# Vector engine: software pipelining of the gate multiply and skip add in the gates-and-output phase

A Trainium2 kernel in raw Bass, reviewed for correctness before it was run.

## The reference

~~~python
import numpy as np
import jax
import jax.numpy as jnp
def _softmax(x, axis=-1):
    return jax.nn.softmax(x, axis=axis)
def _gelu(x):
    return jax.nn.gelu(x, approximate=True)
def _silu(x):
    return jax.nn.silu(x)
def _sigmoid(x):
    return jax.nn.sigmoid(x)
def _layernorm(x, axis=-1, eps=1e-05):
    m = jnp.mean(x, axis=axis, keepdims=True)
    v = jnp.var(x, axis=axis, keepdims=True)
    return (x - m) / jnp.sqrt(v + eps)
def _scatter_add(tgt, idx, src, axis=0):
    return tgt.at[idx].add(src)
def _segment_sum(src, seg, n):
    return jax.ops.segment_sum(src, seg, n)
kernel_name = 'mk_sandwich_d1_jaxref_r4_b998a3'
def setup_inputs(seed: int=0):
    np.random.seed(seed)
    _w = jnp.asarray
    def _L0_attn_setup():
        import jax, jax.numpy as jnp
        import numpy as np
        B, S, DM, DI, H = (2, 512, 256, 512, 32)
        HD = DI // H
        G = 32
        def _forward(x, in_proj_W, in_proj_b, conv_w, conv_b, dyn_W, dyn_b, dt_c, selB_W, selC_W, seldt_W, beta_W, beta_b, rg_W, rg_b, ug_W, ug_b, Q_W, out_W, D, rms_w, gn_w, gn_b):
            b, s, _ = x.shape
            residual = x
            xn = x * jax.lax.rsqrt(jnp.mean(x * x, -1, keepdims=True) + 1e-06) * rms_w
            proj = xn @ in_proj_W.T + in_proj_b
            z = proj[..., :DI]
            K = proj[..., DI:3 * DI].reshape(b, s, DI, 2)
            V = proj[..., 3 * DI:]
            vc = jax.lax.conv_general_dilated(V.transpose(0, 2, 1), conv_w[:, None, :], (1,), [(3, 0)], feature_group_count=DI, dimension_numbers=('NCH', 'OIH', 'NCH'))
            u = jax.nn.silu(vc + conv_b[None, :, None]).transpose(0, 2, 1)
            dyn = u @ dyn_W.T + dyn_b
            alpha = jax.nn.softplus(dyn[..., :H])
            omega = dyn[..., H:2 * H] + dyn[..., 2 * H:3 * H]
            rope = 1.0 / 10000.0 ** (jnp.arange(H, dtype=jnp.float32) / H)
            omega = omega + jnp.arange(s, dtype=jnp.float32)[None, :, None] * rope
            dt = jax.nn.softplus(dt_c) / (alpha + jnp.abs(omega) + 0.0001)
            dt = dt + jax.nn.softplus(u @ seldt_W.T)
            sel_B = (u @ selB_W.T).reshape(b, s, H, 1, 2)
            sel_C = (u @ selC_W.T).reshape(b, s, H, 1, 2)
            Kh = K.reshape(b, s, H, HD, 2) * sel_B
            a = 0.5 * dt * alpha
            w = 0.5 * dt * omega
            det = (1.0 + a) ** 2 + w * w
            lam2 = ((1.0 - a) ** 2 + w * w) / det
            r_gate = jax.nn.sigmoid(u @ rg_W.T + rg_b)
            vp = jnp.sqrt(jnp.clip(1.0 - lam2 ** r_gate, 1e-06))
            u_gate = jax.nn.sigmoid(u @ ug_W.T + ug_b)
            Vg = u.reshape(b, s, H, HD) * (vp * u_gate)[..., None]
            Q = (u @ Q_W.T).reshape(b, s, H, HD, 2) * sel_C
            beta = jax.nn.sigmoid(u @ beta_W.T + beta_b)
            A11 = (1.0 - a * a - w * w) / det
            A12 = 2.0 * w / det
            def step(Sc, inp):
                a11, a12, bt, k, v = inp
                S0, S1 = (Sc[..., 0], Sc[..., 1])
                r0 = a11[..., None] * S0 + a12[..., None] * S1
                r1 = -a12[..., None] * S0 + a11[..., None] * S1
                Sr = jnp.stack([r0, r1], -1)
                err = v - jnp.sum(k * Sr, -1)
                Sn = Sr + bt[..., None, None] * err[..., None] * k
                return (Sn, Sn)
            xs = (jnp.swapaxes(A11, 0, 1), jnp.swapaxes(A12, 0, 1), jnp.swapaxes(beta, 0, 1), jnp.swapaxes(Kh, 0, 1), jnp.swapaxes(Vg, 0, 1))
            S0 = jnp.zeros((b, H, HD, 2), x.dtype)
            _, Y = jax.lax.scan(step, S0, xs)
            Y = jnp.moveaxis(Y, 0, 1)
            y = jnp.sum(Q * Y, -1).reshape(b, s, DI)
            yg = y.transpose(0, 2, 1).reshape(b, G, DI // G, s)
            mu = jnp.mean(yg, (2, 3), keepdims=True)
            var = jnp.var(yg, (2, 3), keepdims=True)
            yg = (yg - mu) * jax.lax.rsqrt(var + 1e-05)
            y = (yg.reshape(b, DI, s) * gn_w[None, :, None] + gn_b[None, :, None]).transpose(0, 2, 1)
            y = y * jax.nn.silu(z)
            y = y + D * u
            return residual + y @ out_W.T
        key = jax.random.key(seed)
        ks = list(jax.random.split(key, 12))
        r = lambda k, shp, std: jax.random.normal(k, shp, jnp.float32) * std
        sel_std = 1.0 / float(np.sqrt(DI))
        return dict(x=jax.random.normal(ks[0], (B, S, DM), jnp.float32), in_proj_W=r(ks[1], (4 * DI, DM), 0.02), in_proj_b=jnp.zeros((4 * DI,), jnp.float32), conv_w=r(ks[2], (DI, 4), 0.3), conv_b=jnp.zeros((DI,), jnp.float32), dyn_W=r(ks[3], (3 * H, DI), 0.02), dyn_b=jnp.zeros((3 * H,), jnp.float32), dt_c=jnp.full((H,), 0.5, jnp.float32), selB_W=r(ks[4], (2 * H, DI), sel_std), selC_W=r(ks[5], (2 * H, DI), sel_std), seldt_W=r(ks[6], (H, DI), sel_std), beta_W=r(ks[7], (H, DI), sel_std), beta_b=jnp.zeros((H,), jnp.float32), rg_W=r(ks[8], (H, DI), sel_std), rg_b=jnp.ones((H,), jnp.float32), ug_W=r(ks[9], (H, DI), sel_std), ug_b=jnp.full((H,), -1.0, jnp.float32), Q_W=jnp.repeat(jnp.eye(DI, dtype=jnp.float32), 2, axis=0), out_W=r(ks[10], (DM, DI), 0.02), D=jnp.zeros((DI,), jnp.float32), rms_w=jnp.ones((DM,), jnp.float32), gn_w=jnp.ones((DI,), jnp.float32), gn_b=jnp.zeros((DI,), jnp.float32))
    _L0_attn_in = _L0_attn_setup()
    def _L0_ffn_setup():
        import jax, jax.numpy as jnp
        import numpy as np
        B, T, D, F_FF, E, K = (8, 512, 256, 1024, 8, 2)
        key = jax.random.key(seed)
        ks = jax.random.split(key, 6)
        s = 1.0 / np.sqrt(D)
        return {'x': jax.random.normal(ks[0], (B, T, D), jnp.float32), 'Wr': jax.random.normal(ks[1], (D, E), jnp.float32) * s, 'W1': jax.random.normal(ks[2], (E, D, F_FF), jnp.float32) * s, 'b1': jax.random.normal(ks[3], (E, F_FF), jnp.float32) * 0.01, 'W2': jax.random.normal(ks[4], (E, F_FF, D), jnp.float32) * (1.0 / np.sqrt(F_FF)), 'b2': jax.random.normal(ks[5], (E, D), jnp.float32) * 0.01}
    _L0_ffn_in = _L0_ffn_setup()
    _d = {'L0_attn_x': _L0_attn_in['x'], 'L0_attn_in_proj_W': _L0_attn_in['in_proj_W'], 'L0_attn_in_proj_b': _L0_attn_in['in_proj_b'], 'L0_attn_conv_w': _L0_attn_in['conv_w'], 'L0_attn_conv_b': _L0_attn_in['conv_b'], 'L0_attn_dyn_W': _L0_attn_in['dyn_W'], 'L0_attn_dyn_b': _L0_attn_in['dyn_b'], 'L0_attn_dt_c': _L0_attn_in['dt_c'], 'L0_attn_selB_W': _L0_attn_in['selB_W'], 'L0_attn_selC_W': _L0_attn_in['selC_W'], 'L0_attn_seldt_W': _L0_attn_in['seldt_W'], 'L0_attn_beta_W': _L0_attn_in['beta_W'], 'L0_attn_beta_b': _L0_attn_in['beta_b'], 'L0_attn_rg_W': _L0_attn_in['rg_W'], 'L0_attn_rg_b': _L0_attn_in['rg_b'], 'L0_attn_ug_W': _L0_attn_in['ug_W'], 'L0_attn_ug_b': _L0_attn_in['ug_b'], 'L0_attn_Q_W': _L0_attn_in['Q_W'], 'L0_attn_out_W': _L0_attn_in['out_W'], 'L0_attn_D': _L0_attn_in['D'], 'L0_attn_rms_w': _L0_attn_in['rms_w'], 'L0_attn_gn_w': _L0_attn_in['gn_w'], 'L0_attn_gn_b': _L0_attn_in['gn_b'], 'L0_ffn_Wr': _L0_ffn_in['Wr'], 'L0_ffn_W1': _L0_ffn_in['W1'], 'L0_ffn_b1': _L0_ffn_in['b1'], 'L0_ffn_W2': _L0_ffn_in['W2'], 'L0_ffn_b2': _L0_ffn_in['b2']}
    _x0 = _d['L0_attn_x']
    _d['L0_attn_x'] = jax.random.normal(jax.random.fold_in(jax.random.key(seed), 1), (2, 2048, 256), dtype=_x0.dtype)
    del _x0
    return _d
def reference(L0_attn_x, L0_attn_in_proj_W, L0_attn_in_proj_b, L0_attn_conv_w, L0_attn_conv_b, L0_attn_dyn_W, L0_attn_dyn_b, L0_attn_dt_c, L0_attn_selB_W, L0_attn_selC_W, L0_attn_seldt_W, L0_attn_beta_W, L0_attn_beta_b, L0_attn_rg_W, L0_attn_rg_b, L0_attn_ug_W, L0_attn_ug_b, L0_attn_Q_W, L0_attn_out_W, L0_attn_D, L0_attn_rms_w, L0_attn_gn_w, L0_attn_gn_b, L0_ffn_Wr, L0_ffn_W1, L0_ffn_b1, L0_ffn_W2, L0_ffn_b2):
    def _L0_attn_ref(x, in_proj_W, in_proj_b, conv_w, conv_b, dyn_W, dyn_b, dt_c, selB_W, selC_W, seldt_W, beta_W, beta_b, rg_W, rg_b, ug_W, ug_b, Q_W, out_W, D, rms_w, gn_w, gn_b):
        import jax, jax.numpy as jnp
        import numpy as np
        B, S, DM, DI, H = (2, 512, 256, 512, 32)
        HD = DI // H
        G = 32
        def _forward(x, in_proj_W, in_proj_b, conv_w, conv_b, dyn_W, dyn_b, dt_c, selB_W, selC_W, seldt_W, beta_W, beta_b, rg_W, rg_b, ug_W, ug_b, Q_W, out_W, D, rms_w, gn_w, gn_b):
            b, s, _ = x.shape
            residual = x
            xn = x * jax.lax.rsqrt(jnp.mean(x * x, -1, keepdims=True) + 1e-06) * rms_w
            proj = xn @ in_proj_W.T + in_proj_b
            z = proj[..., :DI]
            K = proj[..., DI:3 * DI].reshape(b, s, DI, 2)
            V = proj[..., 3 * DI:]
            vc = jax.lax.conv_general_dilated(V.transpose(0, 2, 1), conv_w[:, None, :], (1,), [(3, 0)], feature_group_count=DI, dimension_numbers=('NCH', 'OIH', 'NCH'))
            u = jax.nn.silu(vc + conv_b[None, :, None]).transpose(0, 2, 1)
            dyn = u @ dyn_W.T + dyn_b
            alpha = jax.nn.softplus(dyn[..., :H])
            omega = dyn[..., H:2 * H] + dyn[..., 2 * H:3 * H]
            rope = 1.0 / 10000.0 ** (jnp.arange(H, dtype=jnp.float32) / H)
            omega = omega + jnp.arange(s, dtype=jnp.float32)[None, :, None] * rope
            dt = jax.nn.softplus(dt_c) / (alpha + jnp.abs(omega) + 0.0001)
            dt = dt + jax.nn.softplus(u @ seldt_W.T)
            sel_B = (u @ selB_W.T).reshape(b, s, H, 1, 2)
            sel_C = (u @ selC_W.T).reshape(b, s, H, 1, 2)
            Kh = K.reshape(b, s, H, HD, 2) * sel_B
            a = 0.5 * dt * alpha
            w = 0.5 * dt * omega
            det = (1.0 + a) ** 2 + w * w
            lam2 = ((1.0 - a) ** 2 + w * w) / det
            r_gate = jax.nn.sigmoid(u @ rg_W.T + rg_b)
            vp = jnp.sqrt(jnp.clip(1.0 - lam2 ** r_gate, 1e-06))
            u_gate = jax.nn.sigmoid(u @ ug_W.T + ug_b)
            Vg = u.reshape(b, s, H, HD) * (vp * u_gate)[..., None]
            Q = (u @ Q_W.T).reshape(b, s, H, HD, 2) * sel_C
            beta = jax.nn.sigmoid(u @ beta_W.T + beta_b)
            A11 = (1.0 - a * a - w * w) / det
            A12 = 2.0 * w / det
            def step(Sc, inp):
                a11, a12, bt, k, v = inp
                S0, S1 = (Sc[..., 0], Sc[..., 1])
                r0 = a11[..., None] * S0 + a12[..., None] * S1
                r1 = -a12[..., None] * S0 + a11[..., None] * S1
                Sr = jnp.stack([r0, r1], -1)
                err = v - jnp.sum(k * Sr, -1)
                Sn = Sr + bt[..., None, None] * err[..., None] * k
                return (Sn, Sn)
            xs = (jnp.swapaxes(A11, 0, 1), jnp.swapaxes(A12, 0, 1), jnp.swapaxes(beta, 0, 1), jnp.swapaxes(Kh, 0, 1), jnp.swapaxes(Vg, 0, 1))
            S0 = jnp.zeros((b, H, HD, 2), x.dtype)
            _, Y = jax.lax.scan(step, S0, xs)
            Y = jnp.moveaxis(Y, 0, 1)
            y = jnp.sum(Q * Y, -1).reshape(b, s, DI)
            yg = y.transpose(0, 2, 1).reshape(b, G, DI // G, s)
            mu = jnp.mean(yg, (2, 3), keepdims=True)
            var = jnp.var(yg, (2, 3), keepdims=True)
            yg = (yg - mu) * jax.lax.rsqrt(var + 1e-05)
            y = (yg.reshape(b, DI, s) * gn_w[None, :, None] + gn_b[None, :, None]).transpose(0, 2, 1)
            y = y * jax.nn.silu(z)
            y = y + D * u
            return residual + y @ out_W.T
        return _forward(x, in_proj_W, in_proj_b, conv_w, conv_b, dyn_W, dyn_b, dt_c, selB_W, selC_W, seldt_W, beta_W, beta_b, rg_W, rg_b, ug_W, ug_b, Q_W, out_W, D, rms_w, gn_w, gn_b)
    def _L0_ffn_ref(x, Wr, W1, b1, W2, b2):
        import jax, jax.numpy as jnp
        import numpy as np
        B, T, D, F_FF, E, K = (8, 512, 256, 1024, 8, 2)
        pooled = x.mean(axis=1)
        logits = pooled @ Wr
        top_scores, top_idx = jax.lax.top_k(logits, K)
        weights = jax.nn.softmax(top_scores, axis=-1)
        W1s, b1s = (W1[top_idx], b1[top_idx])
        W2s, b2s = (W2[top_idx], b2[top_idx])
        h = jnp.einsum('btd,bkdf->bktf', x, W1s) + b1s[:, :, None, :]
        h = jax.nn.gelu(h, approximate=False)
        y = jnp.einsum('bktf,bkfd->bktd', h, W2s) + b2s[:, :, None, :]
        out = jnp.einsum('bk,bktd->btd', weights, y)
        return out
    x = L0_attn_x
    x = x + _layernorm(_L0_attn_ref(_layernorm(x, axis=-1), L0_attn_in_proj_W, L0_attn_in_proj_b, L0_attn_conv_w, L0_attn_conv_b, L0_attn_dyn_W, L0_attn_dyn_b, L0_attn_dt_c, L0_attn_selB_W, L0_attn_selC_W, L0_attn_seldt_W, L0_attn_beta_W, L0_attn_beta_b, L0_attn_rg_W, L0_attn_rg_b, L0_attn_ug_W, L0_attn_ug_b, L0_attn_Q_W, L0_attn_out_W, L0_attn_D, L0_attn_rms_w, L0_attn_gn_w, L0_attn_gn_b), axis=-1)
    x = x + _layernorm(_L0_ffn_ref(_layernorm(x, axis=-1), L0_ffn_Wr, L0_ffn_W1, L0_ffn_b1, L0_ffn_W2, L0_ffn_b2), axis=-1)
    return x
_drawn_inputs = setup_inputs
def setup_inputs(seed=0):
    import zlib
    import numpy as np
    out = dict(_drawn_inputs(seed))
    spreads = {'L0_attn_in_proj_b': (0.0, 0.1),
     'L0_attn_conv_b': (0.0, 0.1),
     'L0_attn_dyn_b': (0.0, 0.1),
     'L0_attn_dt_c': (0.5, 0.2),
     'L0_attn_beta_b': (0.0, 0.1),
     'L0_attn_rg_b': (1.0, 0.2),
     'L0_attn_ug_b': (-1.0, 0.2),
     'L0_attn_D': (0.0, 0.1),
     'L0_attn_rms_w': (1.0, 0.2),
     'L0_attn_gn_w': (1.0, 0.2),
     'L0_attn_gn_b': (0.0, 0.1)}
    factors = {}
    for name, (base, spread) in spreads.items():
        noise = np.random.default_rng([zlib.crc32(name.encode()), seed]).standard_normal(out[name].shape)
        drawn = base * np.exp(spread * noise) if base else spread * noise
        out[name] = jnp.asarray(drawn.astype(out[name].dtype))
    for name, factor in factors.items():
        out[name] = (out[name] * factor).astype(out[name].dtype)
    return out
~~~

## The kernel before

This version passed the check below.

Parts that the change does not touch are left out, as marked.

~~~python
from contextlib import ExitStack
import concourse.bass as bass
from concourse import mybir
F32 = mybir.dt.float32
U32 = mybir.dt.uint32
ALU = mybir.AluOpType
ACT = mybir.ActivationFunctionType
AX = mybir.AxisListType
P = 128
B, S, DM, DI, H, HD = 2, 2048, 256, 512, 32, 16
L = S // P
KM, KI = DM // P, DI // P
NCH = S // 512
NSM = 11
E, FF = 8, 1024
FT = FF // P
NV = KI * NCH
NF = NCH * 2 * FT
KR1, KR2, WR = 3, 5, 4
UNITS = [14 + 9 * i // 4 for i in range(L + 1)]
C_CW, C_CB, C_BV, C_BZ, C_D, C_GW, C_GB, C_RMS = 0, 16, 20, 24, 28, 32, 36, 40
NCOL = 42
def build(nc, x, wv, wz, wk, wq, wsm, wo, cols, bk_row, bsm_row, dtc_row, rope, ident_d, group_d,
          wr, w1, b1, w2, b2, out):
    with ExitStack() as ctx:
        def sb(name, shape, dt=F32):
            return ctx.enter_context(nc.sbuf_tensor(name, shape, dt))
        def sem(name):
            return ctx.enter_context(nc.semaphore(name))
# ... lines 30 to 35 left out
        coef = sb("coef", [P, 11 * 512])
        work = sb("work", [P, 7680])
        col = sb("col", [P, NCOL])
        bk_s = sb("bk_s", [1, 2 * DI])
        bsm_s = sb("bsm_s", [P, NSM * H])
# ... lines 41 to 49 left out
        kap_d = nc.dram_tensor("kap_d", (L, P, 2 * DI), F32).ap()
        x1_d = nc.dram_tensor("x1_d", (P, L, DM), F32).ap()
        ps = ctx.enter_context(nc.psum_tensor("ps", [P, 8, 512], F32))
        def k_ring(slot):
            return kz[:, slot * 1024:(slot + 1) * 1024].rearrange("p (i n) -> p i n", i=2)
        def k1(i):
            return k_ring(i % KR1)
        def k2_slot(j):
            return (0, 2, 1, 3, 4)[j % KR2]
        def k2(j):
            return k_ring(k2_slot(j))
        y_tok = kz[:, 5120:13312].rearrange("p (j n) -> p j n", j=L)
        hid = kz[:, 3072:5120]
        x2T = kz[:, 5120:9216].rearrange("p (k t) -> p k t", k=KM)
# ... lines 64 to 67 left out
        VB = 19 * P
        vbuf = [work[:, i * VB:(i + 1) * VB].rearrange("p (j c) -> p j c", c=P) for i in range(2)]
        sall = coef[:].rearrange("p (q j h) -> p q j h", q=NSM, j=L)
        sall_j = coef[:].rearrange("p (q j h) -> p j q h", q=NSM, j=L)
        uT3 = uT[:].rearrange("p (g t) -> p g t", g=KI)
        x_in = uT[:, 0:L * DM].rearrange("p (j d) -> p j d", j=L)
        x_c = uT[:, L * DM:2 * L * DM].rearrange("p (j d) -> p j d", j=L)
# ... lines 75 to 81 left out
        G_, H_, RHO, CV, CVS = 0, 4, 8, 9, 10
        PSt = work[:, 0:3072].rearrange("p (a c n) -> p a c n", a=2, c=3)
        tmp = work[:, 3072:7680]
        mt = work[:, 0:3072].rearrange("p (c o g i) -> p c o g i", o=2, g=KI, i=3)
        st6 = small[:, 0:96].rearrange("p (j s) -> p j s", s=6)
        mv = small[:, 96:128].rearrange("p (j s) -> p j s", s=2)
        mean1, rs1 = small[:, 128:144], small[:, 144:160]
        t0, t1, t2 = small[:, 160:176], small[:, 176:192], small[:, 192:208]
        gst6 = small[:, 208:304].rearrange("p (g n s) -> p g n s", g=KI, n=NCH)
        gmv = small[:, 304:312].rearrange("p (g s) -> p g s", s=2)
        gq = small[:, 312:320].rearrange("p (g s) -> p g s", s=2)
# ... lines 93 to 155 left out
        sz_ready = sem("sz_ready")
        y2_ready = sem("y2_ready")
        o_ready = sem("o_ready")
        o_used = sem("o_used")
# ... lines 160 to 179 left out
        act_chain = sem("act_chain")
        def szb(i):
            return work[:, (i % 2) * 512:(i % 2 + 1) * 512]
        def y2(n):
            return work[:, 2048 + (n % 2) * 2048:2048 + (n % 2 + 1) * 2048].rearrange("p (g t) -> p g t", g=KI)
        def hbuf(i):
            return hid[:, (i % 4) * 512:(i % 4 + 1) * 512]
        def k_stored_count(b, i):
            return 16 * (b * len(range(i % KR1, L - 3, KR1)) + i // KR1 + 1)
        def k_loaded_count(b, j):
            per = len([q for q in range(3, L) if q % KR2 == j % KR2])
            return 16 * (b * per + len([q for q in range(3, j + 1) if q % KR2 == j % KR2]))
        def HS(n):
            return work[:, n * 512:(n + 1) * 512].rearrange("p (j h) -> p j h", j=L)
        block = ctx.enter_context(nc.Block())
        @block.sync
        def _(sp):
            def load(dst, src):
                sp.dma_start(dst, src).then_inc(consts_loaded, 16)
            def load_x(b):
                if b > 0:
                    sp.wait_ge(y2_ready, b * NV)
                sp.dma_start(x_in, x[b].rearrange("(c j) d -> c j d", j=L)).then_inc(x_loaded, 16)
            def load_wa(b):
# ... lines 204 to 212 left out
            def choose_experts(b):
                sp.wait_ge(idx_ready, b + 1)
                chosen = []
                for e in range(2):
# ... lines 217 to 220 left out
                    sp.dma_start(b2_s[:, e], b2[bass.ds(ex, 1)].to_broadcast([P, DM])).then_inc(eb_loaded, 16)
                return chosen
            def load_pairs(b, chosen, first, last):
                for p in range(first, last):
# ... lines 225 to 232 left out
            def pairs_for(units):
                return min(max((units - 1) // 2 + WR, WR), NF // 2)
            load_x(0)
            load(ident[:], ident_d[:])
            load(col[:], cols[:])
            load_wa(0)
            load(bk_s[:], bk_row[:])
# ... lines 240 to 246 left out
            for b in range(B):
# ... lines 248 to 270 left out
                for j in range(3, L):
                    if b > 0 and j == 5:
                        sp.wait_ge(out_ready, b)
                        sp.dma_start(out[b - 1].rearrange("(c j) d -> c j d", j=L), x1_back).then_inc(out_stored, 16)
# ... lines 275 to 288 left out
        def _(pe):
# ... lines 290 to 298 left out
            def values(b):
                pe.wait_ge(wa_loaded, b * 32 + 32)
                pe.wait_ge(xt_done, b * L + L)
                for i in range(KI * NCH):
                    g, n = i // NCH, i % NCH
                    if i >= 4:
                        pe.wait_ge(v_done, b * NV + i - 3)
                    for k in range(KM):
                        t = mm(ps[:, i % 4, :], wv_s[:, k, g * P:(g + 1) * P], xnT[:, k, n * 512:(n + 1) * 512],
                               start=(k == 0), stop=(k == KM - 1))
                    t.then_inc(v_ready, 1)
            def head_projections(b):
                pe.wait_ge(u_ready, b * KI + KI)
                for j in range(L):
                    if j >= 2:
                        pe.wait_ge(sm_done, b * L + j - 1)
                    for k in range(KI):
                        t = mm(ps[:, 6 + j % 2, 0:NSM * H], uT3[:, k, j * P:(j + 1) * P], wsm_s[:, k, :],
                               start=(k == 0), stop=(k == KI - 1))
                    t.then_inc(sm_ready, 1)
            def token_u(b, i, j):
# ... lines 320 to 323 left out
                for g in range(KI):
                    t = tr(ps[:, (2 if i < L else 4) + i % 2, g * P:(g + 1) * P], uT3[:, g, j * P:(j + 1) * P], ident[:])
                t.then_inc(ut_ready, 1)
            def keys(b):
                pe.wait_ge(v_done, b * NV + KI * NCH)
                pe.wait_ge(wk_loaded, b * 16 + 16)
                for i in range(L):
# ... lines 331 to 361 left out
            def turn_y(b, j):
                pe.wait_ge(kq_used, 2 * L * b + L + j + 1)
                if j >= 2:
                    pe.wait_ge(yt_done, b * L + j - 1)
                else:
                    pe.wait_ge(start_used, b + 1)
                for g in range(KI):
# ... lines 369 to 372 left out
            def queries(b):
# ... lines 374 to 376 left out
                for j in range(L):
# ... lines 378 to 381 left out
                    for c in range(2):
                        for k in range(KI):
                            t = mm(ps[:, 2 * (j % 2) + c, :], uT3[:, k, j * P:(j + 1) * P], wq_s[:, k, c, :],
                                   start=(k == 0), stop=(k == KI - 1))
                    t.then_inc(kq_ready, 1)
# ... lines 387 to 397 left out
            def gates_and_output(b):
                pe.wait_ge(kq_used, 2 * L * b + 2 * L)
                pe.wait_ge(ut_used, 2 * L * b + 2 * L)
                def z(n):
                    for g in range(KI):
                        i = n * KI + g
                        if i >= 4:
                            pe.wait_ge(sz_ready, b * NV + i - 3)
                        for k in range(KM):
                            t = mm(ps[:, i % 4, :], wz_s[:, k, g * P:(g + 1) * P],
                                   xnT[:, k, n * 512:(n + 1) * 512], start=(k == 0), stop=(k == KM - 1))
                        t.then_inc(z_ready, 1)
                z(0)
                for n in range(NCH):
                    if n + 1 < NCH:
                        z(n + 1)
                    pe.wait_ge(y2_ready, b * NV + (n + 1) * KI)
                    for q in range(4):
                        j = 4 * n + q
                        if j >= 2:
                            pe.wait_ge(o_used, b * L + j - 1)
                        for g in range(KI):
                            t = mm(ps[:, 4 + j % 2, 0:DM], y2(n)[:, g, q * P:(q + 1) * P], wo_s[:, g, :],
                                   start=(g == 0), stop=(g == KI - 1))
                        t.then_inc(o_ready, 1)
# ... lines 423 to 438 left out
            def experts(b, first, last):
# ... lines 440 to 451 left out
                def down(i):
# ... lines 453 to 455 left out
                    pe.wait_ge(w2s_ready, b * (NF // 2) + p + 1)
                    if f == 0 and n > 0:
                        pe.wait_ge(f_used, b * NCH + n)
                    for q in range(4):
                        t = mm(ps[:, 6 + q // 2, (q % 2) * DM:(q % 2 + 1) * DM], hbuf(i)[:, q * P:(q + 1) * P],
                               w2_r[r][:, f % 2, :], start=(f == 0 and q % 2 == 0), stop=(f == 2 * FT - 1),
                               skip_group_check=True)
                    t.then_inc(d_done, 1)
# ... lines 464 to 471 left out
            for b in range(B):
# ... lines 473 to 480 left out
                if b > 0:
                    experts(b - 1, UNITS[L], NF)
                    pe.wait_ge(f_used, b * NCH)
                queries(b)
                group_sums(b)
# ... lines 486 to 490 left out
        def _(act):
# ... lines 492 to 500 left out
            def normed_x(b):
                root(b, 1, t1, mv[:, :, 1], eps5)
                root(b, 2, t1, t0, eps6)
                for j in range(L):
                    act.wait_ge(xt_ready, b * L + j + 1)
                    for k in range(KM):
                        t = af(xnT[:, k, j * P:(j + 1) * P], ps[:, 4 + j % 2, k * P:(k + 1) * P], ACT.Copy,
                               scale=col[:, C_RMS + k:C_RMS + k + 1])
                    t.then_inc(xt_done, 1)
            def values_and_u(b):
                for g in range(KI + 1):
                    if g < KI:
                        if g >= 2:
                            act.wait_ge(conv_done, b * KI + g - 1)
                        for n in range(NCH):
                            i = g * NCH + n
                            act.wait_ge(v_ready, b * NV + i + 1)
                            af(vbuf[g % 2][:, 3 + 4 * n:7 + 4 * n, :],
                               ps[:, i % 4, :].rearrange("p (j c) -> p j c", c=P),
                               ACT.Identity, bias=col[:, C_BV + g:C_BV + g + 1]).then_inc(v_done, 1)
                    if g >= 1:
                        act.wait_ge(conv_done, b * KI + g)
                        af(uT3[:, g - 1, :], uT3[:, g - 1, :], ACT.Silu).then_inc(u_ready, 1)
            def heads(b):
                act.wait_ge(hd_vec, b * 5 + 1)
# ... lines 526 to 536 left out
                act.wait_ge(hd_vec, b * 5 + 5)
                af(work[:, 12 * 512:15 * 512], work[:, 9 * 512:12 * 512], ACT.Sqrt).then_inc(hd_act, 1)
            def passes(b):
                act.wait_ge(end_ready, b * 2 + 2)
# ... lines 541 to 550 left out
                for j in range(L):
                    act.wait_ge(yt_ready, b * L + j + 1)
                    af(y_tok[:, j], ps[:, 6 + j % 2, :], ACT.Copy).then_inc(yt_done, 1)
            def gates_and_norms(b):
                root(b, 3, gt, gt, eps5)
                act.wait_ge(xr_loaded, b * 16 + 16)
                for n in range(NCH):
                    for g in range(KI):
                        i = n * KI + g
                        act.wait_ge(z_ready, b * NV + i + 1)
                        if i >= 2:
                            act.wait_ge(y2_ready, b * NV + i - 1)
                        af(szb(i), ps[:, i % 4, :], ACT.Silu, bias=col[:, C_BZ + g:C_BZ + g + 1]
                           ).then_inc(sz_ready, 1)
                        if i == 0:
                            act.wait_ge(gn_ready, b + 1)
                        yn = y_tok[:, 4 * n:4 * n + 4, g * P:(g + 1) * P]
                        af(yn, yn, ACT.Identity, scale=gA[:, g:g + 1], bias=gB[:, g:g + 1]).then_inc(yn_ready, 1)
                    for j in range(4 * n, 4 * n + 4):
# ... lines 570 to 591 left out
            def experts(b, first, last):
# ... lines 593 to 598 left out
                for i in range(first, last):
# ... lines 600 to 610 left out
                    af(hbuf(i), ps[:, 4 + i % 2, :], ACT.Gelu, bias=b1_s[:, f // FT, f % FT:f % FT + 1]
                       ).then_inc(h_done, 1)
                    if f == 0 and n > 0:
                        evict(n - 1)
                if last == NF:
                    evict(NCH - 1)
            def last_root(b):
                act.wait_ge(fin_vec, b + 1)
# ... lines 619 to 637 left out
        def _(dve):
# ... lines 639 to 644 left out
            tt, tsc = v.tensor_tensor, v.tensor_scalar
            def stt(o, a, s1, c, op0, op1):
                return v.scalar_tensor_tensor(out=o, in0=a, scalar=s1, in1=c, op0=op0, op1=op1)
            MUL, ADD, SUB, MAX = ALU.mult, ALU.add, ALU.subtract, ALU.max
            def after(n):
                dve.wait_ge(vec_chain, n)
            def mark(ins):
                n_chain[0] += 1
                ins.then_inc(vec_chain, 1)
                return n_chain[0]
            def stats(j, src):
                return mark(v.bn_stats(st6[:, j, :], src))
            def moments(seen):
                mean, var = mv[:, :, 0], mv[:, :, 1]
                after(seen)
                a = mark(tt(mean, st6[:, :, 1], st6[:, :, 4], ADD))
                d = mark(tt(dd, st6[:, :, 1], st6[:, :, 4], SUB))
                q = mark(tt(var, st6[:, :, 2], st6[:, :, 5], ADD))
                after(d)
                d = mark(stt(dd, dd, 0.25, dd, MUL, MUL))
                after(a)
                mark(tsc(mean, mean, 0.5, None, MUL))
                after(d)
                return stt(var, var, 1.0 / DM, dd, MUL, ADD)
            def inverse_std(b, k, seen):
                moments(seen).then_inc(st_vec, 1)
                dve.wait_ge(st_vec, b * 5 + k)
                dve.wait_ge(st_act, b * 6 + k)
                link(v.reciprocal(rs2, t1))
                stt(nb, mv[:, :, 0], -1.0, rs2, MUL, MUL).then_inc(ln_ready, 1)
            def normed_x(b):
                dve.wait_ge(x_loaded, b * 16 + 16)
# ... lines 677 to 688 left out
                for j in range(L):
                    tsc(x_c[:, j, :], x_in[:, j, :], mv[:, j, 0:1], t2[:, j:j + 1], SUB, MUL).then_inc(xc_ready, 1)
                link(stt(nb1, mv[:, :, 0], -1.0, rs1, MUL, MUL))
            def convolution(b):
                for g in range(KI):
                    dve.wait_ge(v_done, b * NV + (g + 1) * NCH)
                    V, acc = vbuf[g % 2], uT3[:, g, :].rearrange("p (j c) -> p j c", c=P)
                    link(v.memset(V[:, 0:3, 0:1], 0.0))
                    link(v.tensor_copy(V[:, 0:3, 1:P], V[:, L:L + 3, 0:P - 1]))
                    w = lambda k: col[:, C_CW + 4 * g + k:C_CW + 4 * g + k + 1]
                    link(tsc(acc, V[:, 3:19, :], w(3), col[:, C_CB + g:C_CB + g + 1], MUL, ADD))
                    for k in (2, 1):
                        link(stt(acc, V[:, k:k + L, :], w(k), acc, MUL, ADD))
                    stt(acc, V[:, 0:L, :], w(0), acc, MUL, ADD).then_inc(conv_done, 1)
                    dve.wait_ge(conv_done, b * KI + g + 1)
            def heads(b):
# ... lines 705 to 716 left out
                dve.wait_ge(hd_act, b * 8 + 3)
                link(stt(HS(0), sall[:, 0], 0.0, HS(0), MAX, ADD))
                link(stt(HS(1), sall[:, 3], 0.0, HS(1), MAX, ADD))
                link(stt(spc, dtc_s[:], 0.0, sp_t, MAX, ADD))
                dve.wait_ge(hd_act, b * 8 + 4)
                dve.wait_ge(hd_act, b * 8 + 5)
                link(stt(HS(5), HS(4), 1e-4, HS(0), ADD, ADD))
                link(v.reciprocal(HS(5), HS(5)))
                link(tt(HS(5), HS(5), spc.unsqueeze(1).to_broadcast([P, L, H]), MUL))
                link(tt(HS(5), HS(5), HS(1), ADD))
                link(stt(HS(6), HS(5), 0.5, HS(0), MUL, MUL))
                link(stt(HS(7), HS(5), 0.5, HS(3), MUL, MUL))
                link(tt(HS(8), HS(6), HS(6), MUL))
                link(tt(HS(2), HS(7), HS(7), MUL))
# ... lines 731 to 743 left out
                link(tsc(HS(0), HS(0), 1e-16, None, ADD))
                link(stt(HS(1), HS(7), 2.0, HS(4), MUL, MUL))
                link(tt(HS(10), HS(0), HS(0), MUL))
                link(tt(HS(3), HS(1), HS(1), MUL))
# ... lines 748 to 754 left out
                link(v.reciprocal(HS(4), HS(4)))
                link(stt(HS(9), HS(9), -2.0, HS(4), MUL, MUL))
                tsc(HS(9), HS(9), 1e-6, None, MAX).then_inc(hd_vec, 1)
                dve.wait_ge(hd_vec, b * 5 + 5)
# ... lines 759 to 771 left out
                link(tt(HS(1), HS(1), HS(5), MUL))
                link(v.tensor_copy(work[:, 3072:3584 + 512].rearrange("p (q j h) -> p q j h", q=2, j=L)[:, :, 0], work[:, 0:1024].rearrange("p (q j h) -> p q j h", q=2, j=L)[:, :, 0]))
                for j in range(1, L):
                    o = work[:, 3072:4096].rearrange("p (q j h) -> p q j h", q=2, j=L)
                    prod = work[:, 1024:1088].rearrange("p (q h) -> p q h", q=2)
                    link(tt(prod, o[:, :, j - 1], HS(0)[:, j:j + 1].to_broadcast([P, 2, H]), MUL))
                    link(tt(HS(3)[:, 0], o[:, 1, j - 1], HS(1)[:, j], MUL))
# ... lines 779 to 789 left out
                link(tt(cf[:, G_ + 0], C, HS(2), MUL))
                link(stt(cf[:, G_ + 1], Sn, -1.0, HS(3), MUL, MUL))
                link(tt(cf[:, G_ + 2], Sn, HS(2), MUL))
                link(tt(cf[:, G_ + 3], C, HS(3), MUL))
                link(tt(cf[:, H_ + 1], Sn, sall[:, 4], MUL))
                link(tt(cf[:, H_ + 0], C, sall[:, 4], MUL))
                link(stt(cf[:, H_ + 2], Sn, -1.0, sall[:, 7], MUL, MUL))
                link(tt(cf[:, H_ + 3], C, sall[:, 7], MUL))
                ef = endf[:].rearrange("p (q c h) -> p q c h", q=4, c=3)
# ... lines 799 to 804 left out
            def by_head(ap, n):
                return ap.rearrange("p i (h d) -> p i h d", h=H) if n else ap.rearrange("p (h d) -> p h d", h=H)
            def wide(ap):
                return ap.unsqueeze(len(ap.shape)).to_broadcast([*ap.shape, HD])
            def pass_1(b):
                X = tmp[:, 0:2048].rearrange("p (a i n) -> p a i n", a=2, i=2)
                g = tmp[:, 2048:3072].rearrange("p (a n) -> p a n", a=2)
                Z = tmp[:, 3072:4096].rearrange("p (a n) -> p a n", a=2)
                vs = [tmp[:, 4096:4608], wshare[:, 2048:2560]]
                R = wshare[:, 0:2048].rearrange("p (a i n) -> p a i n", a=2, i=2)
                at = {}
                def rotate(i, a):
                    if i >= 1:
                        dve.wait_ge(k_ready, b * L + i)
                    K = by_head(ps[:, 0:2, :], 1)
                    if a == 0:
                        dve.wait_ge(kq_ready, 2 * L * b + i + 1)
                        at["r0"] = mark(tt(by_head(R[:, 0], 1), K, wide(cf[:, G_:G_ + 2, L - 1 - i]), MUL))
                    else:
                        tt(by_head(R[:, 1], 1), K, wide(cf[:, G_ + 2:G_ + 4, L - 1 - i]), MUL).then_inc(kq_used, 1)
                def rotated(i):
                    after(at["r0"])
                    dve.wait_ge(kq_used, 2 * L * b + i + 1)
                    if i >= KR1:
                        dve.wait_ge(k_stored[i % KR1], k_stored_count(b, i - KR1))
                    tt(k1(i), R[:, :, 0], R[:, :, 1], ADD).then_inc(k_ready, 1)
                def value(i):
                    dve.wait_ge(ut_ready, 2 * L * b + i + 1)
                    if i >= 2:
                        after(at["z"])
                    tt(by_head(vs[i % 2], 0), by_head(ps[:, 2 + i % 2, :], 0), wide(cf[:, CVS, L - 1 - i]), MUL).then_inc(ut_used, 1)
                def summed():
                    after(at["z"])
                    at["sum"] = mark(tt(PSt[:, :, 2], PSt[:, :, 2], Z, ADD))
                rotate(0, 0)
                rotate(0, 1)
# ... lines 841 to 844 left out
                dve.wait_ge(k_ready, b * L + 1)
                at["x"] = mark(tt(X, k.unsqueeze(2).to_broadcast([P, 2, 2, DI]),
                                  k.unsqueeze(1).to_broadcast([P, 2, 2, DI]), MUL))
                rotate(1, 1)
                value(1)
                after(at["x"])
                mark(tsc(PSt[:, 0, 0], X[:, 0, 0], -1.0, 1.0, MUL, ADD))
                mark(tsc(PSt[:, 1, 1], X[:, 1, 1], -1.0, 1.0, MUL, ADD))
                mark(tsc(PSt[:, 0, 1], X[:, 0, 1], -1.0, None, MUL))
                at["p"] = mark(tsc(PSt[:, 1, 0], X[:, 1, 0], -1.0, None, MUL))
                dve.wait_ge(ut_used, 2 * L * b + 1)
                at["z"] = at["sum"] = mark(tt(PSt[:, :, 2], k, vs[0].unsqueeze(1).to_broadcast([P, 2, DI]), MUL))
                rotated(1)
                for i in range(1, L):
                    k = k1(i)
                    kb = k.unsqueeze(1).to_broadcast([P, 2, 2, DI])
                    more = i + 1 < L
                    after(at["p"])
                    dve.wait_ge(k_ready, b * L + i + 1)
                    at["x"] = mark(tt(X, PSt[:, :, 0:2], kb, MUL))
                    if i >= 2:
                        summed()
                    if more:
                        rotate(i + 1, 0)
                    after(at["x"])
                    at["g"] = mark(tt(g, X[:, :, 0], X[:, :, 1], ADD))
                    if more:
                        rotate(i + 1, 1)
                    after(at["g"])
                    at["x"] = mark(tt(X, g.unsqueeze(2).to_broadcast([P, 2, 2, DI]), kb, MUL))
                    if more:
                        rotated(i + 1)
                    after(at["x"])
                    at["p"] = mark(tt(PSt[:, :, 0:2], PSt[:, :, 0:2], X, SUB))
                    if more:
                        value(i + 1)
                    dve.wait_ge(ut_used, 2 * L * b + i + 1)
                    after(at["sum"])
                    at["z"] = mark(tt(Z, g, vs[i % 2].unsqueeze(1).to_broadcast([P, 2, DI]), MUL))
                summed()
                after(at["sum"])
            def chunk_scan(b):
                ef = endf[:].rearrange("p (o a c h) -> p o a c h", o=2, a=2, c=3)
                for o in range(2):
                    X = tmp[:, o * 1536:o * 1536 + 3072].rearrange("p (a c n) -> p a c n", a=2, c=3)
# ... lines 890 to 903 left out
            def pass_2(b):
                st = work[:, 0:1024].rearrange("p (i n) -> p i n", i=2)
                sr = work[:, 1024:2048].rearrange("p (i n) -> p i n", i=2)
                Y = tmp[:, 0:1024].rearrange("p (i n) -> p i n", i=2)
                e, vh = tmp[:, 1024:1536], tmp[:, 1536:2048]
                X = tmp[:, 2048:4096].rearrange("p (a i n) -> p a i n", a=2, i=2)
                at = {}
                def value(j):
                    dve.wait_ge(ut_ready, 2 * L * b + L + j + 1)
                    if j >= 1:
                        after(at["e"])
                    tt(by_head(vh, 0), by_head(ps[:, 4 + j % 2, :], 0), wide(cf[:, CV, j]), MUL).then_inc(ut_used, 1)
                def turn(j, i):
                    after(at["st"])
                    at["o"] = mark(tt(by_head(X[:, i], 1), by_head(st, 1), wide(cf[:, H_ + 2 * i:H_ + 2 * i + 2, j]), MUL))
                def turned(j):
                    after(at["o"])
                    at["o"] = mark(tt(X[:, :, 0], X[:, :, 0], X[:, :, 1], ADD))
                def query(j):
                    after(at["o"])
                    dve.wait_ge(kq_ready, 2 * L * b + L + j + 1)
                    tt(k2(j), X[:, :, 0], ps[:, 2 * (j % 2):2 * (j % 2) + 2, :], MUL).then_inc(kq_used, 1)
# ... lines 926 to 930 left out
                for j in range(L):
                    k = k2(j)
                    after(at["st"])
                    if j >= 3:
                        dve.wait_ge(k_loaded[j % KR2], k_loaded_count(b, j))
                    mark(tt(by_head(sr[:, 0], 0), by_head(st[:, 0], 0), wide(cf[:, RHO, j]), MUL))
                    at["sr"] = mark(tt(by_head(sr[:, 1], 0), by_head(st[:, 1], 0), wide(cf[:, RHO, j]), MUL))
                    if j >= 1:
                        turn(j - 1, 0)
                    after(at["sr"])
                    at["y"] = mark(tt(Y, k, sr, MUL))
                    if j >= 1:
                        turn(j - 1, 1)
                    after(at["y"])
                    at["e"] = mark(tt(e, Y[:, 0], Y[:, 1], ADD))
                    if j >= 1:
                        turned(j - 1)
                    after(at["e"])
                    dve.wait_ge(ut_used, 2 * L * b + L + j + 1)
                    at["e"] = mark(tt(e, vh, e, SUB))
                    if j >= 1:
                        query(j - 1)
                    after(at["e"])
                    at["y"] = mark(tt(Y, k, e.unsqueeze(1).to_broadcast([P, 2, DI]), MUL))
                    after(at["y"])
                    at["st"] = mark(tt(st, sr, Y, ADD))
                    if j + 1 < L:
                        value(j + 1)
                    if j % 4 == 2 and j > 4:
                        group_stats(b, j // 4 - 1)
                turn(L - 1, 0)
                turn(L - 1, 1)
                turned(L - 1)
                query(L - 1)
                dve.wait_ge(kq_used, 2 * L * b + 2 * L)
                group_stats(b, NCH - 1)
            def group_stats(b, n):
                dve.wait_ge(yt_done, b * L + 4 * n + 4)
                for g in range(KI):
                    link(v.bn_stats(gst6[:, g, n, :], y_tok[:, 4 * n:4 * n + 4, g * P:(g + 1) * P]))
            def group_norm(b):
                for g in range(KI):
                    link(v.bn_aggr(gmv[:, g, :], gst6[:, g].rearrange("p n s -> p (n s)")))
                link(v.tensor_copy(gq[:, :, 0], gmv[:, :, 0]))
                link(tt(gq[:, :, 1], gmv[:, :, 0], gmv[:, :, 0], MUL))
                tt(gq[:, :, 1], gq[:, :, 1], gmv[:, :, 1], ADD).then_inc(gq_ready, 1)
                dve.wait_ge(gq_ready, b + 1)
                dve.wait_ge(gsum_ready, b + 1)
                link(v.tensor_copy(gsb, ps[:, 6, 0:8].rearrange("p (g s) -> p g s", s=2)))
                link(tt(gt, gsb[:, :, 0], gsb[:, :, 0], MUL))
                tt(gt, gsb[:, :, 1], gt, SUB).then_inc(st_vec, 1)
                dve.wait_ge(st_vec, b * 5 + 3)
                dve.wait_ge(st_act, b * 6 + 3)
                link(v.reciprocal(gA, gt))
                link(tt(gA, gA, col[:, C_GW:C_GW + KI], MUL))
                link(tt(gB, gsb[:, :, 0], gA, MUL))
                tt(gB, col[:, C_GB:C_GB + KI], gB, SUB).then_inc(gn_ready, 1)
            def residual(b, n):
                for j in range(4 * n, 4 * n + 4):
                    dve.wait_ge(xl_ready, b * L + j + 1)
                    dve.wait_ge(o_ready, b * L + j + 1)
                    tt(r_tok[:, j], r_tok[:, j], ps[:, 4 + j % 2, 0:DM], ADD).then_inc(o_used, 1)
                    if j > 0:
                        dve.wait_ge(o_used, b * L + j)
                        seen = stats(j - 1, r_tok[:, j - 1])
                if n == NCH - 1:
                    dve.wait_ge(o_used, b * L + L)
                    seen = stats(L - 1, r_tok[:, L - 1])
                return seen
            def gates_and_norms(b):
                for n in range(NCH):
                    for g in range(KI):
                        i = n * KI + g
                        ty = work[:, 1024 + (i % 2) * 512:1536 + (i % 2) * 512]
                        dve.wait_ge(yn_ready, b * NV + i + 1)
                        link(tt(ty.rearrange("p (j c) -> p j c", c=P), y_tok[:, 4 * n:4 * n + 4, g * P:(g + 1) * P],
                                szb(i).rearrange("p (j c) -> p j c", c=P), MUL))
                        if n >= 2:
                            dve.wait_ge(o_ready, b * L + 4 * (n - 1))
                        stt(y2(n)[:, g, :], uT3[:, g, n * 512:(n + 1) * 512], col[:, C_D + g:C_D + g + 1], ty, MUL, ADD).then_inc(y2_ready, 1)
                    if n >= 1:
                        residual(b, n - 1)
                inverse_std(b, 4, residual(b, NCH - 1))
                for j in range(L):
                    dve.wait_ge(rn_ready, b * L + j + 1)
                    tt(x1_tok[:, j], r_tok[:, j], x_re[:, j], ADD).then_inc(x1_ready, 1)
                    if j > 0:
                        dve.wait_ge(x1_ready, b * L + j)
                        stats(j - 1, x1_tok[:, j - 1])
                dve.wait_ge(x1_ready, b * L + L)
                inverse_std(b, 5, stats(L - 1, x1_tok[:, L - 1]))
            def router(b):
                dve.wait_ge(x2t_done, b * L + L)
                link(v.tensor_reduce(pooled, pool_j, AX.X, ADD))
                tsc(pooled, pooled, 1.0 / S, None, MUL).then_inc(pooled_ready, 1)
                dve.wait_ge(pooled_ready, b + 1)
                dve.wait_ge(logit_ready, b + 1)
                link(v.tensor_copy(lg, ps[0:1, 6, 0:E]))
                link(v.max(mx8, lg))
                link(v.max_index(idx[:], mx8, lg))
                tt(wrow[:, 3:4], mx8[:, 1:2], mx8[:, 0:1], SUB).then_inc(idx_ready, 1)
                dve.wait_ge(idx_ready, b + 1)
                dve.wait_ge(st_act, b * 6 + 6)
                link(tsc(wrow[:, 1:2], wrow[:, 2:3], 1.0, None, ADD))
                link(v.reciprocal(wrow[:, 0:1], wrow[:, 1:2]))
                tt(wrow[:, 1:2], wrow[:, 0:1], wrow[:, 2:3], MUL).then_inc(wrow_ready, 1)
                dve.wait_ge(wrow_ready, b + 1)
                dve.wait_ge(wb_ready, b + 1)
                v.tensor_copy(wbc, ps[:, 7, 0:2]).then_inc(wbc_ready, 1)
                dve.wait_ge(wbc_ready, b + 1)
            def expert_norm(b):
                x1 = x1_tok if b == B - 1 else x1_back
                b2c = b2_s[:, 0]
                dve.wait_ge(eb_loaded, b * 64 + 64)
                link(tsc(b2c, b2c, wbc[:, 0:1], None, MUL))
                link(stt(b2c, b2_s[:, 1], wbc[:, 1:2], b2c, MUL, ADD))
                for j in range(L):
                    dve.wait_ge(f_used, b * NCH + j // 4 + 1)
                    t = mark(tt(r_tok[:, j], r_tok[:, j], b2c, ADD))
                    if j > 0:
                        after(t - (2 if j > 1 else 1))
                        stats(j - 1, r_tok[:, j - 1])
                after(t)
                moments(stats(L - 1, r_tok[:, L - 1])).then_inc(fin_vec, 1)
                dve.wait_ge(fin_vec, b + 1)
                dve.wait_ge(fin_act, b + 1)
                link(v.reciprocal(rs2, t1))
                stt(nb, mv[:, :, 0], -1.0, rs2, MUL, MUL).then_inc(fin_ln, 1)
                if b < B - 1:
                    dve.wait_ge(x1_loaded, 16 * b + 16)
                for j in range(L):
                    dve.wait_ge(fn_ready, b * L + j + 1)
                    t = tt(x1[:, j], r_tok[:, j], x1[:, j], ADD)
                t.then_inc(out_ready, 1)
                dve.wait_ge(out_ready, b + 1)
            link(v.memset(eps5, 1e-5))
            link(v.memset(eps6, 1e-6))
            link(v.memset(one_c, 1.0))
            v.memset(onerow[:], 1.0).then_inc(const_ready, 1)
            dve.wait_ge(const_ready, 1)
            dve.wait_ge(consts_loaded, 16 * 9)
            for b in range(B):
# ... lines 1073 to 1084 left out
def program(nc, arrays):
    def dram(name, a):
        return nc.dram_tensor(f"in_{name}", a.shape, F32, kind="ExternalInput").ap()
    args = {name: dram(name, a) for name, a in arrays.items()}
    out = nc.dram_tensor("out", (B, S, DM), F32, kind="ExternalOutput").ap()
    build(nc, **args, out=out)
def kernel(**inputs):
# ... lines 1092 to 1096 left out
    def by_component(w):
        return np.moveaxis(w.reshape(-1, 2, w.shape[-1]), 1, 0)
    def tiles(v):
        return v.reshape(-1, P).T
    cw = t["a_conv_w"].reshape(KI, P, 4).transpose(1, 0, 2).reshape(P, 16)
    dyn, dynb = t["a_dyn_W"], t["a_dyn_b"]
# ... lines 1103 to 1123 left out
    r = run_bass_kernel_spmd(nc, [{f"in_{k}": v for k, v in arrays.items()}], core_ids=[0])
    return r.results[0]["out"]
~~~

## The change

The gating step forms `y * silu(z)` and then adds `D * u`, and the second instruction had to wait for the first on the same engine. The new loop runs the multiply of tile i before the multiply-add of tile i-1, so the wait for a tile's product is covered by the next tile's multiply. The two `gated` buffers alternate, with `y2_ready` protecting their reuse. The residual adds and their statistics still follow each group of four tiles.

~~~diff
--- before.py
+++ after.py
@@ -997,20 +997,27 @@
                     dve.wait_ge(o_used, b * L + L)
                     seen = stats(L - 1, r_tok[:, L - 1])
                 return seen
             def gates_and_norms(b):
-                for n in range(NCH):
-                    for g in range(KI):
-                        i = n * KI + g
-                        ty = work[:, 1024 + (i % 2) * 512:1536 + (i % 2) * 512]
+                def gated(i):
+                    return work[:, 1024 + (i % 2) * 512:1536 + (i % 2) * 512]
+                for i in range(NV + 1):
+                    if i < NV:
+                        n, g = i // KI, i % KI
                         dve.wait_ge(yn_ready, b * NV + i + 1)
-                        link(tt(ty.rearrange("p (j c) -> p j c", c=P), y_tok[:, 4 * n:4 * n + 4, g * P:(g + 1) * P],
-                                szb(i).rearrange("p (j c) -> p j c", c=P), MUL))
+                        if i >= 2:
+                            dve.wait_ge(y2_ready, b * NV + i - 1)
+                        t = mark(tt(gated(i).rearrange("p (j c) -> p j c", c=P),
+                                    y_tok[:, 4 * n:4 * n + 4, g * P:(g + 1) * P],
+                                    szb(i).rearrange("p (j c) -> p j c", c=P), MUL))
+                    if i >= 1:
+                        n, g = (i - 1) // KI, (i - 1) % KI
+                        after(t - 1 if i < NV else t)
                         if n >= 2:
                             dve.wait_ge(o_ready, b * L + 4 * (n - 1))
-                        stt(y2(n)[:, g, :], uT3[:, g, n * 512:(n + 1) * 512], col[:, C_D + g:C_D + g + 1], ty, MUL, ADD).then_inc(y2_ready, 1)
-                    if n >= 1:
-                        residual(b, n - 1)
+                        stt(y2(n)[:, g, :], uT3[:, g, n * 512:(n + 1) * 512], col[:, C_D + g:C_D + g + 1], gated(i - 1), MUL, ADD).then_inc(y2_ready, 1)
+                    if i % KI == 0 and i >= 2 * KI:
+                        residual(b, i // KI - 2)
                 inverse_std(b, 4, residual(b, NCH - 1))
                 for j in range(L):
                     dve.wait_ge(rn_ready, b * L + j + 1)
                     tt(x1_tok[:, j], r_tok[:, j], x_re[:, j], ADD).then_inc(x1_ready, 1)
~~~

## The check

The check is the build for the chip, then a run in the instruction-level simulator with its race detector on. The run must end, and the outputs must be finite and agree with the reference within bounds. The ways it can end:

A. it passes
B. a data race: two accesses to the same memory (SBUF, PSUM or DRAM) that nothing orders, a PSUM bank conflict among them
C. a semaphore race: a wait that different increments can meet, or an increment or clear that is not ordered with a wait and can change what the wait sees
D. deadlock or hang: instructions wait on each other for ever, whether the build finds the cycle, the simulator stops, or the run times out
E. NaN or inf turns up in an output or on the way
F. wrong values: finite, but they differ from the reference by more than the check allows
G. a read of memory that was never written or still holds another tile's data, or an access out of bounds
H. the build refuses the kernel: no space, an operand or instruction that the hardware rules do not allow, or a check of the builder such as low-precision accumulation
I. the chip stops the program with an error

## The review, before the run

Sizes: `KI = 4`, `NCH = 4`, `NV = 16`, `L = 16`. The loop now runs i = 0..16, with tt(i) the multiply and stt(i-1) the multiply-add.

**Same-engine ordering, safe.**
- RAW on `gated(i-1)`: `after(t - 1 if i < NV else t)`. With no residual in between, t-1 is the mark of tt(i-1). After a residual, t-1 is its last `stats` mark, which is later than tt(i-1). At i = 16, t is still tt(15).
- WAR on `gated(i)`: stt(i-2) read it. The wait `y2_ready >= b*NV + i - 1` is met by exactly that increment.

**Buffers shared with other engines, safe.**
- `szb(i)`: ACT waits for `y2_ready >= b*NV + i - 1` before rewriting it. stt(i-2) comes after tt(i-2), the last reader.
- `y2(n)`: the guard `o_ready >= b*L + 4*(n-1)` is unchanged and uses the n of tile i-1.
- Column ranges in `work` are disjoint: szb 0–1024, gated 1024–2048, y2 2048–6144.

**Counts, safe.** `y2_ready` still rises 16 per batch. Residuals run at i = 8, 12 and 16 for groups 0, 1 and 2, then group 3 after the loop. Operands, shapes and arithmetic are those of the old code.

**Order across engines: the least trusted place.** Each engine follows its own instruction stream and meets the others only through semaphores (the Trainium skill, "Trainium Architecture — The Big Picture"). The moved position of `residual` therefore has to be checked against the order on PE.

PE runs `z(0)`, then at n = 0 `z(1)` (tiles 0–7 in all). It then waits for `y2_ready` 4 and emits the output blocks j = 0..3. Only at n = 1 does it issue `z(2)`, which holds tile 8. Blocks j >= 2 carry `pe.wait_ge(o_used, b * L + j - 1)`, so j = 2 needs one `o_used`. The only increments of `o_used` are in `residual`.

In the old DVE order, `residual(b, 0)` followed tile 7. It needed nothing past `z(1)`, so it freed PE to go on to `z(2)`.

In the new order, the trip i = 8 goes as follows:
1. `dve.wait_ge(yn_ready, b * NV + i + 1)` asks for 9.
2. Then come tt(8) and stt(7).
3. Only then does `if i % KI == 0 and i >= 2 * KI` call `residual(b, 0)`.

Trace for b = 0:
- After the trip i = 7, DVE has issued stt(6), so `y2_ready` reaches 7. It then waits for `yn_ready >= 9`.
- ACT has finished tiles 0–7. Its Silu for tile 8 waits for `z_ready >= 9`. Its own `y2_ready >= 7` can be met.
- PE has `z_ready` = 8 and passed `y2_ready >= 4` long ago. It has issued j = 0 and j = 1 and waits at j = 2 for `o_used >= 1`.
- `o_used` is 0, because its first increment is in `residual(0)`, behind DVE's wait.

The cycle is DVE tt(8) → ACT Silu(8) → PE `z(2)` → PE output j = 2 → DVE `residual(0)` → behind DVE tt(8). No other code shown increments `o_used`, `z_ready` or `yn_ready`, and every queue is in order. It does not depend on timing: the first batch stops here. The hangs page of the Trainium skill ("Debugging Trainium Hangs") lists an unsatisfiable set of semaphore waits as a kernel-level cause.

The old order could be kept for this part by calling the residual before the multiply of tile 8 (after stt(7)), or by having PE issue tile 8 before the outputs of group 0.

**Remaining doubt.** ACT's body under `for j in range(4 * n, 4 * n + 4)` is not shown. Whatever it waits on cannot supply `o_used`, so it does not break the cycle. No new unordered access appears before the stop, so a race report ahead of the hang is unlikely.

Chances: A 3%, B 1%, C 1%, D 93%, E 0.5%, F 0.5%, G 0.5%, H 0.5%, I 0%.

Forecast: D.

## The result

The version deadlocked.

~~~text
DeadlockException: Deadlock detected!
simulate(): machine quiescent with 40 timeline(s) still parked — deadlock:
  core 0 I-140: parked on SemWait { wait: SyncWait { sync_type: semaphore, id: 160, ant_name: Some("y2_ready"), wait_mode: sem_ge_imm, wait_value: Some(16), wait_reg: None }, receive_overhead_ns: 0 }
  core 0 I-1433: parked on DeviceAcquire { device: Engine { engine: PE, component: WAIT_STAGE }, role: OTHER, parts: DeviceParts { mask: 65535, mode: 0 } }
  core 0 I-1433: parked on SemWait { wait: SyncWait { sync_type: semaphore, id: 162, ant_name: Some("o_used"), wait_mode: sem_ge_imm, wait_value: Some(1), wait_reg: None }, receive_overhead_ns: 29 }
  core 0 I-1434: parked on DeviceAcquire { device: Engine { engine: PE, component: WAIT_STAGE }, role: OTHER, parts: DeviceParts { mask: 65535, mode: 0 } }
  core 0 I-1435: parked on DeviceAcquire { device: Engine { engine: PE, component: WAIT_STAGE }, role: OTHER, parts: DeviceParts { mask: 65535, mode: 0 } }
  core 0 I-1436: parked on DeviceAcquire { device: Engine { engine: PE, component: WAIT_STAGE }, role: OTHER, parts: DeviceParts { mask: 65535, mode: 0 } }
  core 0 I-1438: parked on DeviceAcquire { device: Engine { engine: PE, component: WAIT_STAGE }, role: OTHER, parts: DeviceParts { mask: 65535, mode: 0 } }
  core 0 I-1439: parked on DeviceAcquire { device: Engine { engine: PE, component: WAIT_STAGE }, role: OTHER, parts: DeviceParts { mask: 65535, mode: 0 } }
  core 0 I-1440: parked on DeviceAcquire { device: Engine { engine: PE, component: WAIT_STAGE }, role: OTHER, parts: DeviceParts { mask: 65535, mode: 0 } }
  core 0 I-1441: parked on DeviceAcquire { device: Engine { engine: PE, component: WAIT_STAGE }, role: OTHER, parts: DeviceParts { mask: 65535, mode: 0 } }
  core 0 I-1443: parked on DeviceAcquire { device: Engine { engine: PE, component: ISSUE_QUEUE }, role: OTHER, parts: DeviceParts { mask: 65535, mode: 0 } }
  core 0 I-4090: parked on SemWait { wait: SyncWait { sync_type: semaphore, id: 158, ant_name: Some("z_ready"), wait_mode: sem_ge_imm, wait_value: Some(9), wait_reg: None }, receive_overhead_ns: 4 }
  core 0 I-7076: parked on SemWait { wait: SyncWait { sync_type: semaphore, id: 120, ant_name: Some("yn_ready"), wait_mode: sem_ge_imm, wait_value: Some(9), wait_reg: None }, receive_overhead_ns: 11 }
  core 0 I-9766: parked on SemWait { wait: SyncWait { sync_type: semaphore, id: 96, ant_name: Some("barrier_Pool_Activation_PE_DVE_SP_gather"), wait_mode: sem_ge_imm, wait_value: Some(4), wait_reg: None }, receive_overhead_ns: 8 }
  Core 0: DVE waits for ACT, ACT waits for PE, PE waits for DVE.
[cut]
~~~

## The repair

A later version passed the same check. Against the failing version:

~~~diff
--- before.py
+++ after.py
@@ -994,35 +994,41 @@
                         dve.wait_ge(o_used, b * L + j)
                         seen = stats(j - 1, r_tok[:, j - 1])
                 if n == NCH - 1:
                     dve.wait_ge(o_used, b * L + L)
                     seen = stats(L - 1, r_tok[:, L - 1])
                 return seen
             def gates_and_norms(b):
                 def gated(i):
                     return work[:, 1024 + (i % 2) * 512:1536 + (i % 2) * 512]
-                for i in range(NV + 1):
-                    if i < NV:
-                        n, g = i // KI, i % KI
-                        dve.wait_ge(yn_ready, b * NV + i + 1)
-                        if i >= 2:
-                            dve.wait_ge(y2_ready, b * NV + i - 1)
-                        t = mark(tt(gated(i).rearrange("p (j c) -> p j c", c=P),
-                                    y_tok[:, 4 * n:4 * n + 4, g * P:(g + 1) * P],
-                                    szb(i).rearrange("p (j c) -> p j c", c=P), MUL))
-                    if i >= 1:
-                        n, g = (i - 1) // KI, (i - 1) % KI
-                        after(t - 1 if i < NV else t)
-                        if n >= 2:
-                            dve.wait_ge(o_ready, b * L + 4 * (n - 1))
-                        stt(y2(n)[:, g, :], uT3[:, g, n * 512:(n + 1) * 512], col[:, C_D + g:C_D + g + 1], gated(i - 1), MUL, ADD).then_inc(y2_ready, 1)
-                    if i % KI == 0 and i >= 2 * KI:
-                        residual(b, i // KI - 2)
+                def gate(i):
+                    n, g = i // KI, i % KI
+                    dve.wait_ge(yn_ready, b * NV + i + 1)
+                    if i >= 2:
+                        dve.wait_ge(y2_ready, b * NV + i - 1)
+                    return mark(tt(gated(i).rearrange("p (j c) -> p j c", c=P),
+                                   y_tok[:, 4 * n:4 * n + 4, g * P:(g + 1) * P],
+                                   szb(i).rearrange("p (j c) -> p j c", c=P), MUL))
+                def skip(i):
+                    n, g = i // KI, i % KI
+                    stt(y2(n)[:, g, :], uT3[:, g, n * 512:(n + 1) * 512], col[:, C_D + g:C_D + g + 1], gated(i), MUL, ADD).then_inc(y2_ready, 1)
+                for n in range(NCH):
+                    if n >= 2:
+                        dve.wait_ge(o_ready, b * L + 4 * (n - 1))
+                    for g in range(KI):
+                        t = gate(KI * n + g)
+                        if g > 0:
+                            after(t - 1)
+                            skip(KI * n + g - 1)
+                    after(t)
+                    skip(KI * n + KI - 1)
+                    if n >= 1:
+                        residual(b, n - 1)
                 inverse_std(b, 4, residual(b, NCH - 1))
                 for j in range(L):
                     dve.wait_ge(rn_ready, b * L + j + 1)
                     tt(x1_tok[:, j], r_tok[:, j], x_re[:, j], ADD).then_inc(x1_ready, 1)
                     if j > 0:
                         dve.wait_ge(x1_ready, b * L + j)
                         stats(j - 1, x1_tok[:, j - 1])
                 dve.wait_ge(x1_ready, b * L + L)
                 inverse_std(b, 5, stats(L - 1, x1_tok[:, L - 1]))
~~~

## Why

**The fault.** The failing loop makes trip i run the multiply of tile i, then the multiply-add of tile i-1, then, on trips 8, 12 and 16, `residual(b, i // KI - 2)`. Trip 8 therefore opens with `dve.wait_ge(yn_ready, b * NV + i + 1)` for tile 8. Only afterwards does it reach `residual(b, 0)`, the code that increments `o_used`. In the version before, `residual(b, n - 1)` at n = 1 came after tile 7 and before any wait for tile 8.

**The three orders for b = 0:**
- DVE: the wait for `yn_ready` 9 comes first, `residual(0)` later.
- ACT: tile 8 starts with `act.wait_ge(z_ready, b * NV + i + 1)`, which is 9. The `yn_ready` increment for tile 8 comes later.
- PE: `z(0)` and `z(1)` give `z_ready` = 8. Then come the outputs of group 0, with `pe.wait_ge(o_used, b * L + j - 1)`, which is 1 at j = 2. `z(2)`, which holds tile 8, is issued only on the next trip over n.

**The cycle.** DVE waits for ACT's tile 8, ACT waits for `z(2)` on PE, and PE waits for `o_used` from `residual(0)` on DVE. The dump agrees in every value: `o_used` 1, `z_ready` 9, `yn_ready` 9, and "DVE waits for ACT, ACT waits for PE, PE waits for DVE."

The other entries are consequences. The PE entries parked on `WAIT_STAGE` and `ISSUE_QUEUE` are queued on the same engine. The wait for `y2_ready` 16 fits `load_x(1)` on SP, where `b * NV` is 16; by then DVE has made only 7 increments, tiles 0 to 6. The barrier wait for 4 looks, by its name, like a gather of the engines that the stuck ones never reach.

**The repair.** The pipeline is now confined to a group of four tiles. Inside `for n in range(NCH)`, the lines `after(t)` and `skip(KI * n + KI - 1)` finish the last tile of the group. Then `if n >= 1:` with `residual(b, n - 1)` runs before `gate` of the next group. So `residual(0)` follows tile 7 and precedes the wait for tile 8, as in the version that passed. PE gets its `o_used`, goes on to `z(2)`, and the cycle is gone. The same holds at tile 12 for `residual(1)`. This is a cure: the order that closed the cycle is removed, and no wait was dropped to get it. The price is that the last multiply-add of each group again waits for its own product.

**Lines that do not matter to the fault.**
- Splitting the body into `gate` and `skip` is only form.
- `after(t - 1)` and the `y2_ready` wait for reuse of `gated` are carried over.
- The `o_ready` wait moved to the head of the group. At n = 2 and n = 3 it asks for 4 and 8, which `residual(0)` and `residual(1)` have already waited for.

**Not settled.** By the code, the failing loop would meet the same cycle at tile 12 if it got past tile 8; this was not run. No run shows what time either pipelined form saves. The failing run ended too early to test the rest of the batch in that order; the passing repair covers only its own order.

## On a chip

By the code the hang would be the same on a chip, because three in-order instruction streams wait on semaphore counts that none of them can reach, whatever the timing. The Trainium skill, "Debugging Trainium Hangs", names an unsatisfiable set of semaphore waits as a kernel-level cause of a hang; a chip run was not made.

## The review in hindsight

The review was right, and the deciding step was to set the new place of `residual` against the order in which PE issues its work: "Only at n = 1 does it issue `z(2)`, which holds tile 8." From there it derived the three parked values, `o_used` 1, `z_ready` 9 and `yn_ready` 9, and all three stand in the dump. Its count of 7 for `y2_ready` also agrees with SP being left waiting for 16.

Its doubt about ACT's unprinted loop over j was handled soundly: nothing there was needed for the cycle, and the dump shows ACT past it, at the `z_ready` wait for tile 8.

One real flaw is in the second remedy, "by having PE issue tile 8 before the outputs of group 0". Taken literally it only moves the stop. In trip 12 DVE would wait for `yn_ready` 13, which needs tile 12 from `z(3)`. PE issues `z(3)` after the outputs of group 1, where j = 6 needs `o_used` 5, and that increment comes from `residual(1)` at the end of the same trip 12. Either remedy has to be applied at every group boundary that has a `residual` call and a tile after it, tiles 8 and 12 (not run). The repair does so.

## What to carry to other kernels

When a loop is pipelined on one engine, list every call that signals another engine and check whether a wait of the next trip now comes before it. Compare that with how far ahead the producing engine runs: here PE was one group of four tiles ahead and `residual` already ran one group behind, so no slack was left and an overlap of a single tile across a group boundary was too much. Correct buffer ordering and correct totals do not show such a cycle; writing the three streams side by side with semaphore values at each boundary can, and did here at tile 8. Draining the pipeline at the boundary and making the signalling call before the next group's first wait was enough to pass here.
